# A change to a kernel

A Trainium2 kernel in Tile for eight cores. Each change is traced through the code before it is run; then its result is given, and at the end why.

## The inputs

From the reference program:

~~~python
kernel_name = 'mk_adj_resnorm_d2_adj_64_15752b'
def setup_float32(seed: int = 0):
    np.random.seed(seed)
    _w = jnp.asarray
    def _rec_inputs():
        import jax
        import jax.numpy as jnp
        _gk = jax.random.key(0)
        x = -0.0005207 + 1.001 * jax.random.normal(jax.random.fold_in(_gk, 1), (16, 1024, 64), jnp.float32)
        _w = (1.0 + jnp.arange(1024, dtype=jnp.float32)) ** -0.5
        _w = _w / _w.mean()
        _pij = jnp.clip(0.015625 * _w[:, None] * _w[None, :], 0.0, 1.0)
        _a = jax.random.uniform(jax.random.fold_in(_gk, 2), (1024, 1024)) < _pij
        _a = jnp.logical_or(_a, jnp.swapaxes(_a, -1, -2))
        _a = jnp.logical_or(_a, jnp.eye(1024, dtype=bool))
        _af = _a.astype(jnp.float32)
        _af = _af * jax.random.uniform(jax.random.fold_in(_gk, 3), (1024, 1024), jnp.float32, 0.05, 1)
        adj = _af
        return x, adj
    x, adj = _rec_inputs()
    def _L0_gnn_setup():
        import jax, jax.numpy as jnp
        import numpy as np
        B, N, C_IN, C_OUT = (16, 2048, 64, 64)
        key = jax.random.key(0)
        ks = jax.random.split(key, 7)
        scale = 1.0 / np.sqrt(C_IN)
        return {'x': jax.random.normal(ks[0], (B, N, C_IN), dtype=jnp.float32), 'adj': jax.random.uniform(ks[1], (N, N), dtype=jnp.float32), 'Wq': jax.random.normal(ks[2], (C_OUT, C_IN), dtype=jnp.float32) * scale, 'bq': jax.random.normal(ks[3], (C_OUT,), dtype=jnp.float32) * scale, 'Wk': jax.random.normal(ks[4], (C_OUT, C_IN), dtype=jnp.float32) * scale, 'bk': jax.random.normal(ks[5], (C_OUT,), dtype=jnp.float32) * scale, 'Wv': jax.random.normal(ks[6], (C_OUT, C_IN), dtype=jnp.float32) * scale}
    _L0_gnn_all = _L0_gnn_setup()
    _L0_gnn_in = {k: v for k, v in _L0_gnn_all.items() if k in ('Wq', 'bq', 'Wk', 'bk', 'Wv', )}
    del _L0_gnn_all
    def _L1_gnn_setup():
        import jax, jax.numpy as jnp
        import numpy as np
        B, N, IN_SIZE, K, OUT = (32, 2048, 64, 2, 64)
        NUM_MATRICES = 2 * K + 1
        key = jax.random.key(0)
        k1, k2, k3, k4 = jax.random.split(key, 4)
        inputs_and_state = jax.random.normal(k1, (B, N, IN_SIZE), dtype=jnp.float32)
        support0 = jax.random.uniform(k2, (N, N), dtype=jnp.float32) / N
        support1 = jax.random.uniform(k3, (N, N), dtype=jnp.float32) / N
        fan_in, fan_out = (IN_SIZE * NUM_MATRICES, OUT)
        std = 1.414 * np.sqrt(2.0 / (fan_in + fan_out))
        weight = jax.random.normal(k4, (fan_in, fan_out), dtype=jnp.float32) * std
        bias = jnp.zeros((OUT,), dtype=jnp.float32)
        return {'inputs_and_state': inputs_and_state, 'support0': support0, 'support1': support1, 'weight': weight, 'bias': bias}
    _L1_gnn_all = _L1_gnn_setup()
    _L1_gnn_in = {k: v for k, v in _L1_gnn_all.items() if k in ('weight', 'bias', )}
    del _L1_gnn_all
    return {
        "x": x,
        "adj": adj,
        "L0_gnn_Wq": _L0_gnn_in["Wq"],
        "L0_gnn_bq": _L0_gnn_in["bq"],
        "L0_gnn_Wk": _L0_gnn_in["Wk"],
        "L0_gnn_bk": _L0_gnn_in["bk"],
        "L0_gnn_Wv": _L0_gnn_in["Wv"],
        "L1_gnn_weight": _L1_gnn_in["weight"],
        "L1_gnn_bias": _L1_gnn_in["bias"],
    }
def setup_inputs():
    return {k: jnp.asarray(v).astype(jnp.bfloat16) for k, v in setup_float32(0).items()}
~~~

## The kernel

This version passes the check below.

~~~python
from concourse import mybir
import concourse.bass as bass
from concourse.masks import make_identity
F32 = mybir.dt.float32
BF = mybir.dt.bfloat16
ACT = mybir.ActivationFunctionType
ALU = mybir.AluOpType
AX = mybir.AxisListType
def T(j):
    return 2 * (j % 4) + j // 4
def input_shard_spec():
    return {"x": (("core_a", "core_b", "hbm"), None, None)}
def kernel(tc, ins, outs):
    nc = tc.nc
    x, adj = ins["x"], ins["adj"]
    wq, bq, wk, bk, wv = (ins["L0_gnn_" + k] for k in ("Wq", "bq", "Wk", "bk", "Wv"))
    w1, b1 = ins["L1_gnn_weight"], ins["L1_gnn_bias"]
    out = outs[0]
    with (
        tc.tile_pool(name="const", bufs=1) as cp,
        tc.tile_pool(name="data", bufs=1) as dp,
        tc.tile_pool(name="small", bufs=2) as sp,
        tc.tile_pool(name="psS", bufs=2, space=bass.MemoryType.PSUM) as psS,
        tc.tile_pool(name="psA", bufs=1, space=bass.MemoryType.PSUM) as psA,
        tc.tile_pool(name="psM", bufs=3, space=bass.MemoryType.PSUM) as psM,
    ):
        nc.scalar.preload_act_table_set("natural_log_exp_and_others")
        x_sb = dp.tile([128, 2, 8, 64], BF, name="x_sb")
        wqkv = cp.tile([64, 3, 64], BF, name="wqkv")
        bk_sb = cp.tile([64, 1], BF, name="bk_sb")
        w1_sb = cp.tile([128, 5, 64], BF, name="w1_sb")
        bias_bc = cp.tile([128, 64], BF, name="bias_bc")
        adj_sb = dp.tile([128, 8, 1024], BF, name="adj_sb")
        xv = x.rearrange("b (p t) c -> p b t c", t=8)
        nc.sync.dma_start(out=x_sb[:, 0], in_=xv[:, 0])
        nc.scalar.dma_start(out=wqkv[:, 0, :], in_=wq[:, :])
        nc.scalar.dma_start(out=wqkv[:, 1, :], in_=wk[:, :])
        nc.sync.dma_start(out=x_sb[:, 1], in_=xv[:, 1])
        nc.scalar.dma_start(out=wqkv[:, 2, :], in_=wv[:, :])
        nc.gpsimd.dma_start(out=bk_sb[:, 0:1], in_=bk[:].rearrange("(p f) -> p f", f=1))
        av = adj.rearrange("(p t) m -> p t m", t=8)
        for i in range(4):
            nc.sync.dma_start(out=adj_sb[:, 2 * i : 2 * i + 2], in_=av[:, 2 * i : 2 * i + 2])
        w1v = w1.rearrange("(k c) o -> c k o", c=64)
        nc.gpsimd.dma_start(out=w1_sb[0:64], in_=w1v)
        nc.gpsimd.dma_start(out=w1_sb[64:128], in_=w1v)
        nc.gpsimd.dma_start(out=bias_bc[:], in_=b1[:].rearrange("(f c) -> f c", f=1).broadcast_to([128, 64]))
        ident = cp.tile([128, 128], BF, name="ident")
        make_identity(nc, ident[:])
        cen = cp.tile([128, 128], BF, name="cen")
        nc.vector.memset(cen[:], 0.0)
        nc.vector.memset(cen[0:64, 0:64], -1.0 / 64)
        nc.vector.memset(cen[64:128, 64:128], -1.0 / 64)
        nc.vector.tensor_add(cen[:], cen[:], ident[:])
        onesblk = cp.tile([128, 2], BF, name="onesblk")
        nc.vector.memset(onesblk[:], 0.0)
        nc.vector.memset(onesblk[0:64, 0:1], 1.0 / 64)
        nc.vector.memset(onesblk[64:128, 1:2], 1.0 / 64)
        eps = cp.tile([128, 1], F32, name="eps")
        nc.vector.memset(eps[:], 1e-5)
        wvblk = cp.tile([128, 128], BF, name="wvblk")
        nc.vector.memset(wvblk[:], 0.0)
        w3blk = cp.tile([128, 3, 128], BF, name="w3blk")
        nc.gpsimd.memset(w3blk[:], 0.0)
        wqd = cp.tile([64, 2, 64], BF, name="wqd")
        nc.vector.tensor_copy(wqd[:, 0], wqkv[:, 0])
        nc.vector.tensor_copy(wqd[:, 1], wqkv[:, 0])
        psw = psM.tile([128, 512], F32, name="mm")
        for h in range(2):
            nc.tensor.matmul(psw[64 * h : 64 * h + 64, 0:128], lhsT=wqkv[:, 1], rhs=wqd[:], start=True, stop=True, skip_group_check=True)
            nc.tensor.matmul(psw[64 * h : 64 * h + 64, 128:192], lhsT=wqkv[:, 2], rhs=cen[0:64, 0:64], start=True, stop=True, skip_group_check=True)
        nc.tensor.matmul(psw[:, 192:193], lhsT=wqd[:], rhs=bk_sb[:], start=True, stop=True, skip_group_check=True)
        at = cp.tile([128, 128], BF, name="at")
        nc.vector.tensor_copy(at[:], psw[:, 0:128])
        for h in range(2):
            sl = slice(64 * h, 64 * h + 64)
            nc.vector.tensor_copy(wvblk[sl, sl], psw[sl, 128:192])
        dvec = cp.tile([128, 1], F32, name="dvec")
        nc.vector.tensor_copy(dvec[:], psw[:, 192:193])
        w3 = cp.tile([128, 3, 64], F32, name="w3")
        w24 = cp.tile([128, 64], F32, name="w24")
        nc.gpsimd.tensor_add(w24[:], w1_sb[:, 2], w1_sb[:, 4])
        nc.gpsimd.tensor_add(w3[:, 0], w24[:], w24[:])
        nc.gpsimd.tensor_add(w3[:, 1], w1_sb[:, 1], w1_sb[:, 3])
        nc.gpsimd.tensor_sub(w3[:, 2], w1_sb[:, 0], w24[:])
        for h in range(2):
            sl = slice(64 * h, 64 * h + 64)
            nc.gpsimd.tensor_add(w3[sl, 2], w3[sl, 2], ident[sl, sl])
        w3m = cp.tile([128, 4], F32, name="w3m")
        nc.vector.tensor_reduce(w3m[:, 0:3], w3[:], axis=AX.X, op=ALU.add)
        nc.vector.tensor_reduce(w3m[:, 3:4], bias_bc[:], axis=AX.X, op=ALU.add)
        nc.vector.tensor_scalar_mul(w3m[:], w3m[:], 1.0 / 64)
        for k in range(3):
            for h in range(2):
                sl = slice(64 * h, 64 * h + 64)
                nc.vector.tensor_scalar(w3blk[sl, k, sl], w3[sl, k], w3m[sl, k : k + 1], None, op0=ALU.subtract)
        bias_c = cp.tile([128, 64], F32, name="bias_c")
        nc.vector.tensor_scalar(bias_c[:], bias_bc[:], w3m[:, 3:4], None, op0=ALU.subtract)
        xt, gt = [], []
        v_sb = dp.tile([128, 2, 8, 64], BF, name="v_sb")
        for b in range(2):
            pst = psM.tile([128, 4, 128], BF, name="mm")
            for t in range(4):
                nc.tensor.transpose(pst[:, t, :], x_sb[:, b, 2 * t : 2 * t + 2, :].rearrange("p h c -> p (h c)"), ident[:])
            xt_b = dp.tile([128, 512], BF, name=f"xt{b}")
            nc.vector.tensor_copy(xt_b[:], pst[:].rearrange("a t p -> a (t p)"))
            psg = psS.tile([128, 1024], F32, name="S")
            for h in range(2):
                nc.tensor.matmul(psg[:, 512 * h : 512 * h + 512], lhsT=at[64 * h : 64 * h + 64, :], rhs=xt_b[64 * h : 64 * h + 64, :], start=True, stop=True)
            gt_b = dp.tile([128, 1024], BF, name=f"gt{b}")
            nc.vector.tensor_scalar(gt_b[:, 0:512], psg[:, 0:512], dvec[:, 0:1], None, op0=ALU.add)
            nc.scalar.activation(gt_b[:, 512:1024], psg[:, 512:1024], ACT.Identity, bias=dvec[:, 0:1])
            xt.append(xt_b)
            gt.append(gt_b)
        for b in range(2):
            psv = psM.tile([128, 4, 2, 64], F32, name="mm")
            for t in range(4):
                nc.tensor.matmul(psv[:, t], lhsT=xt[b][:, 128 * t : 128 * t + 128], rhs=wvblk[:], start=True, stop=True, skip_group_check=True)
            nc.vector.tensor_copy(v_sb[:, b].rearrange("p (h t) o -> p t h o", h=2), psv[:])
        negm = cp.tile([128, 2, 8], F32, name="negm")
        ssum = cp.tile([128, 2, 8], F32, name="ssum")
        rsum = cp.tile([128, 2, 8], F32, name="rsum")
        E = dp.tile([128, 2, 8, 1024], BF, name="E")
        adjT = dp.tile([128, 8, 8, 128], BF, name="adjT")
        u_sb = dp.tile([128, 2, 8, 64], F32, name="u_sb")
        us = dp.tile([128, 2, 8, 64], BF, name="us")
        def score(b, tm):
            ps = psS.tile([128, 1024], F32, name="S")
            for h in range(2):
                hs = slice(64 * h, 64 * h + 64)
                nc.tensor.matmul(ps[:, 512 * h : 512 * h + 512], lhsT=gt[b][hs, 128 * tm : 128 * tm + 128], rhs=xt[b][hs, :], start=True, stop=True)
            nc.vector.tensor_reduce(negm[:, b, tm : tm + 1], ps[:], axis=AX.X, op=ALU.max, negate=True)
            nc.scalar.activation(E[:, b, tm, :], ps[:], ACT.Exp, bias=negm[:, b, tm : tm + 1], accum_out=ssum[:, b, tm : tm + 1])
            nc.vector.reciprocal(rsum[:, b, tm : tm + 1], ssum[:, b, tm : tm + 1])
        def adj_transpose(tn):
            pt = psM.tile([128, 8, 128], BF, name="mm")
            for tm in range(8):
                nc.tensor.transpose(pt[:, tm, :], adj_sb[:, T(tn), T(tm)::8], ident[:])
            nc.vector.tensor_copy(adjT[:, :, tn, :], pt[:])
        def u_proj(b):
            pu = psM.tile([128, 8, 64], F32, name="mm")
            for tn in range(8):
                for tm in range(8):
                    nc.tensor.matmul(pu[:, tn], lhsT=adjT[:, tm, tn, :], rhs=v_sb[:, b, tm, :], start=tm == 0, stop=tm == 7, skip_group_check=True)
            nc.scalar.copy(u_sb[:, b], pu[:])
        def attend(b):
            acc = psA.tile([128, 512], F32, name="acc")
            nc.tensor.matmul(acc[:], lhsT=cen[:], rhs=xt[b][:], start=True, stop=False, skip_group_check=True)
            for tm in range(8):
                nc.gpsimd.tensor_scalar(us[:, b, tm], u_sb[:, b, tm], rsum[:, b, tm : tm + 1], None, op0=ALU.mult)
                for h in range(2):
                    nc.tensor.matmul(acc[64 * h : 64 * h + 64, :], lhsT=us[:, b, tm], rhs=E[:, b, tm, 512 * h : 512 * h + 512], start=False, stop=tm == 7, skip_group_check=True)
            return acc
        ob = []
        def tail(b, acc):
            yc = sp.tile([128, 512], BF, name="yc")
            sq = sp.tile([128, 512], BF, name="sq")
            nc.vector.tensor_copy(yc[:], acc[:])
            nc.scalar.activation(sq[:], acc[:], ACT.Square)
            psv = psM.tile([128, 4, 2], F32, name="mm")
            for t in range(4):
                nc.tensor.matmul(psv[:, t], lhsT=sq[:, 128 * t : 128 * t + 128], rhs=onesblk[:], start=True, stop=True, skip_group_check=True)
            lnv = sp.tile([128, 8], F32, name="lnv")
            rstd = sp.tile([128, 4, 2], F32, name="rstd")
            nc.scalar.activation(lnv[:], psv[:].rearrange("p t h -> p (t h)"), ACT.Ln, bias=eps[:, 0:1])
            nc.scalar.activation(rstd[:].rearrange("p t h -> p (t h)"), lnv[:], ACT.Exp, scale=-0.5)
            zs = []
            rb = rstd[:].unsqueeze(3).broadcast_to([128, 4, 2, 64])
            for k in range(3):
                pz = psM.tile([128, 4, 2, 64], F32, name="mm")
                for t in range(4):
                    nc.tensor.matmul(pz[:, t], lhsT=yc[:, 128 * t : 128 * t + 128], rhs=w3blk[:, k], start=True, stop=True, skip_group_check=True)
                z = sp.tile([128, 2, 4, 64], BF if k == 0 else F32, name=f"z{k}")
                nc.vector.tensor_tensor(z[:].rearrange("p h t o -> p t h o"), pz[:], rb, op=ALU.mult)
                zs.append(z)
            z0 = sp.tile([128, 8, 64], BF, name="z0b")
            nc.gpsimd.tensor_tensor(z0[:], zs[2][:].rearrange("p h t o -> p (h t) o"), bias_c[:].unsqueeze(1).broadcast_to([128, 8, 64]), op=ALU.add)
            z2 = zs[0][:].rearrange("p h t o -> p (h t) o")
            z1 = zs[1][:].rearrange("p h t o -> p (h t) o")
            a_sb = sp.tile([128, 8, 64], BF, name="a_sb")
            for g in range(2):
                pa = psM.tile([128, 4, 64], F32, name="mm")
                for i in range(4):
                    for tm in range(8):
                        nc.tensor.matmul(pa[:, i], lhsT=adjT[:, tm, 4 * g + i, :], rhs=z2[:, tm], start=tm == 0, stop=tm == 7, skip_group_check=True)
                nc.vector.tensor_tensor(a_sb[:, 4 * g : 4 * g + 4], pa[:], z1[:, 4 * g : 4 * g + 4], op=ALU.add)
            o_sb = dp.tile([128, 8, 64], BF, name=f"o{b}")
            for g in range(2):
                py = psM.tile([128, 4, 64], F32, name="mm")
                nc.tensor.matmul(py[:], lhsT=ident[:], rhs=z0[:, 4 * g : 4 * g + 4], start=True, stop=False, skip_group_check=True)
                for i in range(4):
                    for tm in range(8):
                        nc.tensor.matmul(py[:, i], lhsT=adjT[:, tm, 4 * g + i, :], rhs=a_sb[:, tm], start=False, stop=tm == 7, skip_group_check=True)
                sq2 = sp.tile([128, 4, 64], F32, name="sq2")
                nc.scalar.activation(sq2[:], py[:], ACT.Square)
                ss = sp.tile([128, 4], F32, name="ss")
                nc.vector.tensor_reduce(ss[:], sq2[:], axis=AX.X, op=ALU.add)
                ln2 = sp.tile([128, 4], F32, name="ln2")
                rs2 = sp.tile([128, 4], F32, name="rs2")
                nc.scalar.activation(ln2[:], ss[:], ACT.Ln, bias=eps[:, 0:1], scale=1.0 / 64)
                nc.scalar.activation(rs2[:], ln2[:], ACT.Exp, scale=-0.5)
                nc.vector.tensor_tensor(o_sb[:].rearrange("p (i h) c -> p h i c", h=2)[:, g], py[:], rs2[:].unsqueeze(2).broadcast_to([128, 4, 64]), op=ALU.mult)
            return o_sb
        for tm in range(8):
            score(0, tm)
            adj_transpose(tm)
        u_proj(0)
        u_proj(1)
        acc0 = attend(0)
        for tm in range(8):
            score(1, tm)
        ob.append(tail(0, acc0))
        acc1 = attend(1)
        ob.append(tail(1, acc1))
        every = [dp.tile([128, 8, 512], BF, name=f"every{b}") for b in range(2)]
        ov = out.rearrange("(r b) (p t) c -> b p r (t c)", b=2, t=8)
        with tc.collective(replica_groups=[list(range(8))], shared_outs=[every[0][:], every[1][:]], sems=2) as cc:
            for b in range(2):
                inc = cc.remote_dma_broadcast_einops(every[b][:], ob[b][:].rearrange("p t c -> p (t c)"), remote_sem=cc.sems[b], repeat="R p f -> S p R f")
                cc.wait_inc(cc.sems[b], 16, acquire=[every[b][:]])
        for b in range(2):
            nc.sync.dma_start(out=ov[b][:, 0:4], in_=every[b][:, 0:4])
            nc.scalar.dma_start(out=ov[b][:, 4:8], in_=every[b][:, 4:8])
~~~

## The check

Each version is built for the chip and then run in the instruction-level simulator with its race detector on. The run must end, and the outputs must be finite and agree with the reference within bounds. A version can fail by a data race, a semaphore race, a deadlock, NaN or inf, wrong values, a read of memory that it has not written, or a refusal by the build. The simulator fills memory that was never written with NaN and refuses most reads of bytes that still belong to an earlier tile. Tile gives a tile its slot at its first write; tiles of one tag take their slots in the order in which the code first writes them, while other ready work may be reordered; a deadlock over slots is found when the kernel is built.

## Change 1, to the kernel above

~~~diff
--- before.py
+++ after.py
@@ -6,16 +6,11 @@
 ACT = mybir.ActivationFunctionType
 ALU = mybir.AluOpType
 AX = mybir.AxisListType
-def T(j):
-    return 2 * (j % 4) + j // 4
 def input_shard_spec():
     return {"x": (("core_a", "core_b", "hbm"), None, None)}
 def kernel(tc, ins, outs):
     nc = tc.nc
-    x, adj = ins["x"], ins["adj"]
-    wq, bq, wk, bk, wv = (ins["L0_gnn_" + k] for k in ("Wq", "bq", "Wk", "bk", "Wv"))
-    w1, b1 = ins["L1_gnn_weight"], ins["L1_gnn_bias"]
-    out = outs[0]
+    E = mybir.EngineType
     with (
         tc.tile_pool(name="const", bufs=1) as cp,
         tc.tile_pool(name="data", bufs=1) as dp,
@@ -24,200 +19,264 @@
         tc.tile_pool(name="psA", bufs=1, space=bass.MemoryType.PSUM) as psA,
         tc.tile_pool(name="psM", bufs=3, space=bass.MemoryType.PSUM) as psM,
     ):
-        nc.scalar.preload_act_table_set("natural_log_exp_and_others")
-        x_sb = dp.tile([128, 2, 8, 64], BF, name="x_sb")
-        wqkv = cp.tile([64, 3, 64], BF, name="wqkv")
-        bk_sb = cp.tile([64, 1], BF, name="bk_sb")
-        w1_sb = cp.tile([128, 5, 64], BF, name="w1_sb")
-        bias_bc = cp.tile([128, 64], BF, name="bias_bc")
-        adj_sb = dp.tile([128, 8, 1024], BF, name="adj_sb")
-        xv = x.rearrange("b (p t) c -> p b t c", t=8)
-        nc.sync.dma_start(out=x_sb[:, 0], in_=xv[:, 0])
-        nc.scalar.dma_start(out=wqkv[:, 0, :], in_=wq[:, :])
-        nc.scalar.dma_start(out=wqkv[:, 1, :], in_=wk[:, :])
-        nc.sync.dma_start(out=x_sb[:, 1], in_=xv[:, 1])
-        nc.scalar.dma_start(out=wqkv[:, 2, :], in_=wv[:, :])
-        nc.gpsimd.dma_start(out=bk_sb[:, 0:1], in_=bk[:].rearrange("(p f) -> p f", f=1))
-        av = adj.rearrange("(p t) m -> p t m", t=8)
+        adjT = dp.tile([128, 8, 8, 128], BF, name="adjT")
+        every = [dp.tile([128, 8, 512], BF, name=f"every{b}") for b in range(2)]
+        with (
+            tc.collective(replica_groups=[list(range(8))], shared_outs=[adjT[:], every[0][:], every[1][:]], sems=3) as cc,
+            tc.manual_schedule(engines={E.PE, E.DVE, E.Activation}),
+        ):
+            body(tc, ins, outs, cc, cp, dp, sp, psS, psA, psM, adjT, every)
+def body(tc, ins, outs, cc, cp, dp, sp, psS, psA, psM, adjT, every):
+    nc = tc.nc
+    x, adj = ins["x"], ins["adj"]
+    wq, wk, bk, wv = (ins["L0_gnn_" + k] for k in ("Wq", "Wk", "bk", "Wv"))
+    w1, b1 = ins["L1_gnn_weight"], ins["L1_gnn_bias"]
+    out = outs[0]
+    ident = cp.tile([128, 128], BF, name="ident")
+    make_identity(nc, ident[:])
+    x_sb = dp.tile([128, 2, 8, 64], BF, name="x_sb")
+    wqk = cp.tile([64, 3, 64], BF, name="wqk")
+    bk_sb = cp.tile([64, 1], BF, name="bk_sb")
+    w1_sb = cp.tile([128, 5, 64], BF, name="w1_sb")
+    bias_bc = cp.tile([128, 64], BF, name="bias_bc")
+    adj_sb = dp.tile([128, 1024], BF, name="adj_sb")
+    xv = x.rearrange("b (p t) c -> p b t c", t=8)
+    nc.sync.dma_start(out=x_sb[:, 0], in_=xv[:, 0])
+    nc.scalar.dma_start(out=wqk[:, 0, :], in_=wq[:, :])
+    nc.scalar.dma_start(out=wqk[:, 1, :], in_=wk[:, :])
+    nc.sync.dma_start(out=bk_sb[:, 0:1], in_=bk[:].rearrange("(p f) -> p f", f=1))
+    pid = nc.sync.partition_id()
+    nc.sync.dma_start(out=adj_sb[:], in_=adj.rearrange("(p t) m -> p t m", t=8)[:, bass.ds(pid, 1), :].rearrange("p t m -> p (t m)"))
+    nc.sync.dma_start(out=wqk[:, 2, :], in_=wv[:, :])
+    nc.sync.dma_start(out=x_sb[:, 1], in_=xv[:, 1])
+    nc.scalar.preload_act_table_set("natural_log_exp_and_others")
+    w1v = w1.rearrange("(k c) o -> c k o", c=64)
+    nc.gpsimd.dma_start(out=w1_sb[0:64], in_=w1v)
+    nc.gpsimd.dma_start(out=w1_sb[64:128], in_=w1v)
+    nc.gpsimd.dma_start(out=bias_bc[:], in_=b1[:].rearrange("(f c) -> f c", f=1).broadcast_to([128, 64]))
+    cen = cp.tile([128, 128], BF, name="cen")
+    nc.vector.memset(cen[:], 0.0)
+    nc.vector.memset(cen[0:64, 0:64], -1.0 / 64)
+    nc.vector.memset(cen[64:128, 64:128], -1.0 / 64)
+    onesblk = cp.tile([128, 2], BF, name="onesblk")
+    nc.vector.memset(onesblk[:], 0.0)
+    nc.vector.memset(onesblk[0:64, 0:1], 1.0 / 64)
+    nc.vector.memset(onesblk[64:128, 1:2], 1.0 / 64)
+    eps = cp.tile([128, 1], F32, name="eps")
+    nc.vector.memset(eps[:], 1e-5)
+    wvblk = cp.tile([128, 128], BF, name="wvblk")
+    nc.vector.memset(wvblk[:], 0.0)
+    w3blk = cp.tile([128, 3, 128], BF, name="w3blk")
+    nc.vector.memset(w3blk[:], 0.0)
+    nc.vector.tensor_add(cen[:], cen[:], ident[:])
+    at = cp.tile([128, 128], BF, name="at")
+    dvec = cp.tile([128, 1], F32, name="dvec")
+    xt = [dp.tile([128, 512], BF, name=f"xt{b}") for b in range(2)]
+    gt = [dp.tile([128, 1024], BF, name=f"gt{b}") for b in range(2)]
+    v_sb = dp.tile([128, 8, 2, 64], BF, name="v_sb")
+    negm = cp.tile([128, 2, 8], F32, name="negm")
+    ssum = cp.tile([128, 2, 8], F32, name="ssum")
+    rsum = cp.tile([128, 2, 8], F32, name="rsum")
+    Ex = dp.tile([128, 2, 8, 1024], BF, name="Ex")
+    us = dp.tile([128, 2, 8, 64], BF, name="us")
+    u1 = dp.tile([128, 8, 64], F32, name="u1")
+    def transpose_x(b):
+        pst = psM.tile([128, 4, 128], BF, name="mm")
         for i in range(4):
-            nc.sync.dma_start(out=adj_sb[:, 2 * i : 2 * i + 2], in_=av[:, 2 * i : 2 * i + 2])
-        w1v = w1.rearrange("(k c) o -> c k o", c=64)
-        nc.gpsimd.dma_start(out=w1_sb[0:64], in_=w1v)
-        nc.gpsimd.dma_start(out=w1_sb[64:128], in_=w1v)
-        nc.gpsimd.dma_start(out=bias_bc[:], in_=b1[:].rearrange("(f c) -> f c", f=1).broadcast_to([128, 64]))
-        ident = cp.tile([128, 128], BF, name="ident")
-        make_identity(nc, ident[:])
-        cen = cp.tile([128, 128], BF, name="cen")
-        nc.vector.memset(cen[:], 0.0)
-        nc.vector.memset(cen[0:64, 0:64], -1.0 / 64)
-        nc.vector.memset(cen[64:128, 64:128], -1.0 / 64)
-        nc.vector.tensor_add(cen[:], cen[:], ident[:])
-        onesblk = cp.tile([128, 2], BF, name="onesblk")
-        nc.vector.memset(onesblk[:], 0.0)
-        nc.vector.memset(onesblk[0:64, 0:1], 1.0 / 64)
-        nc.vector.memset(onesblk[64:128, 1:2], 1.0 / 64)
-        eps = cp.tile([128, 1], F32, name="eps")
-        nc.vector.memset(eps[:], 1e-5)
-        wvblk = cp.tile([128, 128], BF, name="wvblk")
-        nc.vector.memset(wvblk[:], 0.0)
-        w3blk = cp.tile([128, 3, 128], BF, name="w3blk")
-        nc.gpsimd.memset(w3blk[:], 0.0)
-        wqd = cp.tile([64, 2, 64], BF, name="wqd")
-        nc.vector.tensor_copy(wqd[:, 0], wqkv[:, 0])
-        nc.vector.tensor_copy(wqd[:, 1], wqkv[:, 0])
-        psw = psM.tile([128, 512], F32, name="mm")
-        for h in range(2):
-            nc.tensor.matmul(psw[64 * h : 64 * h + 64, 0:128], lhsT=wqkv[:, 1], rhs=wqd[:], start=True, stop=True, skip_group_check=True)
-            nc.tensor.matmul(psw[64 * h : 64 * h + 64, 128:192], lhsT=wqkv[:, 2], rhs=cen[0:64, 0:64], start=True, stop=True, skip_group_check=True)
-        nc.tensor.matmul(psw[:, 192:193], lhsT=wqd[:], rhs=bk_sb[:], start=True, stop=True, skip_group_check=True)
-        at = cp.tile([128, 128], BF, name="at")
-        nc.vector.tensor_copy(at[:], psw[:, 0:128])
-        for h in range(2):
-            sl = slice(64 * h, 64 * h + 64)
-            nc.vector.tensor_copy(wvblk[sl, sl], psw[sl, 128:192])
-        dvec = cp.tile([128, 1], F32, name="dvec")
-        nc.vector.tensor_copy(dvec[:], psw[:, 192:193])
-        w3 = cp.tile([128, 3, 64], F32, name="w3")
-        w24 = cp.tile([128, 64], F32, name="w24")
-        nc.gpsimd.tensor_add(w24[:], w1_sb[:, 2], w1_sb[:, 4])
-        nc.gpsimd.tensor_add(w3[:, 0], w24[:], w24[:])
-        nc.gpsimd.tensor_add(w3[:, 1], w1_sb[:, 1], w1_sb[:, 3])
-        nc.gpsimd.tensor_sub(w3[:, 2], w1_sb[:, 0], w24[:])
-        for h in range(2):
-            sl = slice(64 * h, 64 * h + 64)
-            nc.gpsimd.tensor_add(w3[sl, 2], w3[sl, 2], ident[sl, sl])
-        w3m = cp.tile([128, 4], F32, name="w3m")
-        nc.vector.tensor_reduce(w3m[:, 0:3], w3[:], axis=AX.X, op=ALU.add)
-        nc.vector.tensor_reduce(w3m[:, 3:4], bias_bc[:], axis=AX.X, op=ALU.add)
-        nc.vector.tensor_scalar_mul(w3m[:], w3m[:], 1.0 / 64)
+            nc.tensor.transpose(pst[:, i, :], x_sb[:, b, 2 * i : 2 * i + 2, :].rearrange("p h c -> p (h c)"), ident[:])
+        nc.vector.tensor_copy(xt[b][:], pst[:].rearrange("a t p -> a (t p)"))
+    def g_proj(b):
+        for h in range(2):
+            psg = psM.tile([128, 512], F32, name="mm")
+            nc.tensor.matmul(psg[:], lhsT=at[64 * h : 64 * h + 64, :], rhs=xt[b][64 * h : 64 * h + 64, :], start=True, stop=True)
+            if h == 0 and b == 0:
+                nc.vector.tensor_scalar(gt[b][:, 0:512], psg[:], dvec[:, 0:1], None, op0=ALU.add)
+            else:
+                nc.scalar.activation(gt[b][:, 512 * h : 512 * h + 512], psg[:], ACT.Identity, bias=dvec[:, 0:1])
+    def v_proj(b):
+        psv = psM.tile([128, 8, 64], F32, name="mm")
+        for i in range(4):
+            nc.tensor.matmul(psv[:, 2 * i : 2 * i + 2], lhsT=xt[b][:, 128 * i : 128 * i + 128], rhs=wvblk[:], start=True, stop=True, skip_group_check=True)
+        nc.scalar.copy(v_sb[:, :, b], psv[:])
+    S = {}
+    def s_mm(b, t):
+        S[b, t] = ps = psS.tile([128, 1024], F32, name="S")
+        col = 512 * (t % 2) + 128 * (t // 2)
+        for h in range(2):
+            hs = slice(64 * h, 64 * h + 64)
+            nc.tensor.matmul(ps[:, 512 * h : 512 * h + 512], lhsT=gt[b][hs, col : col + 128], rhs=xt[b][hs, :], start=True, stop=True)
+    def s_max(b, t):
+        nc.vector.tensor_reduce(negm[:, b, t : t + 1], S[b, t][:], axis=AX.X, op=ALU.max, negate=True)
+    def s_exp(b, t):
+        nc.scalar.activation(Ex[:, b, t, :], S[b, t][:], ACT.Exp, bias=negm[:, b, t : t + 1], accum_out=ssum[:, b, t : t + 1])
+    def score(b, t):
+        s_mm(b, t)
+        s_max(b, t)
+        s_exp(b, t)
+    transpose_x(0)
+    psw = psM.tile([128, 512], F32, name="mm")
+    for h in range(2):
+        hs = slice(64 * h, 64 * h + 64)
+        nc.tensor.matmul(psw[hs, 0:128], lhsT=wqk[:, 1], rhs=wqk[:, 0].unsqueeze(1).broadcast_to([64, 2, 64]), start=True, stop=True, skip_group_check=True)
+    nc.scalar.copy(at[:], psw[:, 0:128])
+    for h in range(2):
+        hs = slice(64 * h, 64 * h + 64)
+        nc.tensor.matmul(psw[hs, 192:193], lhsT=wqk[:, 0], rhs=bk_sb[:], start=True, stop=True, skip_group_check=True)
+    nc.vector.tensor_copy(dvec[:], psw[:, 192:193])
+    g_proj(0)
+    s_mm(0, 0)
+    s_max(0, 0)
+    s_exp(0, 0)
+    s_mm(0, 1)
+    pt = psM.tile([128, 8, 128], BF, name="mm")
+    for tm in range(8):
+        nc.tensor.transpose(pt[:, tm, :], adj_sb[:, tm::8], ident[:])
+    slot = dp.tile([128, 1024], BF, name="slot")
+    nc.vector.tensor_copy(slot[:], pt[:].rearrange("m t n -> m (t n)"))
+    inc = cc.remote_dma_broadcast_einops(adjT[:].rearrange("m r t n -> m r (t n)"), slot[:], remote_sem=cc.sems[0], repeat="R p f -> S p R f")
+    cc.wait_inc(cc.sems[0], inc, acquire=[adjT[:]])
+    s_max(0, 1)
+    s_exp(0, 1)
+    score(0, 2)
+    transpose_x(1)
+    score(0, 3)
+    psw2 = psM.tile([128, 512], F32, name="mm")
+    for h in range(2):
+        hs = slice(64 * h, 64 * h + 64)
+        nc.tensor.matmul(psw2[hs, 0:64], lhsT=wqk[:, 2], rhs=cen[0:64, 0:64], start=True, stop=True, skip_group_check=True)
+        nc.vector.tensor_copy(wvblk[hs, hs], psw2[hs, 0:64])
+    g_proj(1)
+    score(0, 4)
+    v_proj(0)
+    v_proj(1)
+    score(0, 5)
+    w3 = cp.tile([128, 3, 64], F32, name="w3")
+    w24 = cp.tile([128, 64], F32, name="w24")
+    nc.gpsimd.tensor_add(w24[:], w1_sb[:, 2], w1_sb[:, 4])
+    nc.gpsimd.tensor_add(w3[:, 0], w24[:], w24[:])
+    nc.gpsimd.tensor_add(w3[:, 1], w1_sb[:, 1], w1_sb[:, 3])
+    nc.gpsimd.tensor_sub(w3[:, 2], w1_sb[:, 0], w24[:])
+    for h in range(2):
+        hs = slice(64 * h, 64 * h + 64)
+        nc.gpsimd.tensor_add(w3[hs, 2], w3[hs, 2], ident[hs, hs])
+    w3m = cp.tile([128, 4], F32, name="w3m")
+    nc.vector.tensor_reduce(w3m[:, 0:3], w3[:], axis=AX.X, op=ALU.add)
+    nc.vector.tensor_reduce(w3m[:, 3:4], bias_bc[:], axis=AX.X, op=ALU.add)
+    nc.vector.tensor_scalar_mul(w3m[:], w3m[:], 1.0 / 64)
+    for k in range(3):
+        for h in range(2):
+            hs = slice(64 * h, 64 * h + 64)
+            nc.gpsimd.tensor_scalar(w3blk[hs, k, hs], w3[hs, k], w3m[hs, k : k + 1], None, op0=ALU.subtract)
+    bias_c = cp.tile([128, 64], F32, name="bias_c")
+    nc.gpsimd.tensor_scalar(bias_c[:], bias_bc[:], w3m[:, 3:4], None, op0=ALU.subtract)
+    ob = [dp.tile([128, 8, 64], BF, name=f"o{b}") for b in range(2)]
+    acc = [None, None]
+    def u_proj(half):
+        pu = psM.tile([128, 4, 2, 64], F32, name="mm")
+        for k in range(4):
+            for tm in range(8):
+                nc.tensor.matmul(pu[:, k], lhsT=adjT[:, 4 * half + k, tm, :], rhs=v_sb[:, tm], start=tm == 0, stop=tm == 7, skip_group_check=True)
+        ts = slice(4 * half, 4 * half + 4)
+        nc.vector.tensor_tensor(us[:, 0, ts], pu[:, :, 0], rsum[:, 0, ts].unsqueeze(2).broadcast_to([128, 4, 64]), op=ALU.mult)
+        nc.scalar.copy(u1[:, ts], pu[:, :, 1])
+    def attend_mm(b, t):
+        if t == 0:
+            acc[b] = psA.tile([128, 512], F32, name="acc")
+            nc.tensor.matmul(acc[b][:], lhsT=cen[:], rhs=xt[b][:], start=True, stop=False, skip_group_check=True)
+        for h in range(2):
+            nc.tensor.matmul(acc[b][64 * h : 64 * h + 64, :], lhsT=us[:, b, t], rhs=Ex[:, b, t, 512 * h : 512 * h + 512], start=False, stop=t == 7, skip_group_check=True)
+    def tail(b):
+        a = acc[b]
+        yc = sp.tile([128, 512], BF, name="yc")
+        sq = sp.tile([128, 512], BF, name="sq")
+        nc.vector.tensor_copy(yc[:], a[:])
+        nc.scalar.activation(sq[:], a[:], ACT.Square)
+        yield
+        psv = psM.tile([128, 8], F32, name="mm")
+        for i in range(4):
+            nc.tensor.matmul(psv[:, 2 * i : 2 * i + 2], lhsT=sq[:, 128 * i : 128 * i + 128], rhs=onesblk[:], start=True, stop=True, skip_group_check=True)
+        lnv = sp.tile([128, 8], F32, name="lnv")
+        rstd = sp.tile([128, 8], F32, name="rstd")
+        nc.scalar.activation(lnv[:], psv[:], ACT.Ln, bias=eps[:, 0:1])
+        nc.scalar.activation(rstd[:], lnv[:], ACT.Exp, scale=-0.5)
+        rb = rstd[:].unsqueeze(2).broadcast_to([128, 8, 64])
+        zs = []
         for k in range(3):
-            for h in range(2):
-                sl = slice(64 * h, 64 * h + 64)
-                nc.vector.tensor_scalar(w3blk[sl, k, sl], w3[sl, k], w3m[sl, k : k + 1], None, op0=ALU.subtract)
-        bias_c = cp.tile([128, 64], F32, name="bias_c")
-        nc.vector.tensor_scalar(bias_c[:], bias_bc[:], w3m[:, 3:4], None, op0=ALU.subtract)
-        xt, gt = [], []
-        v_sb = dp.tile([128, 2, 8, 64], BF, name="v_sb")
-        for b in range(2):
-            pst = psM.tile([128, 4, 128], BF, name="mm")
-            for t in range(4):
-                nc.tensor.transpose(pst[:, t, :], x_sb[:, b, 2 * t : 2 * t + 2, :].rearrange("p h c -> p (h c)"), ident[:])
-            xt_b = dp.tile([128, 512], BF, name=f"xt{b}")
-            nc.vector.tensor_copy(xt_b[:], pst[:].rearrange("a t p -> a (t p)"))
-            psg = psS.tile([128, 1024], F32, name="S")
-            for h in range(2):
-                nc.tensor.matmul(psg[:, 512 * h : 512 * h + 512], lhsT=at[64 * h : 64 * h + 64, :], rhs=xt_b[64 * h : 64 * h + 64, :], start=True, stop=True)
-            gt_b = dp.tile([128, 1024], BF, name=f"gt{b}")
-            nc.vector.tensor_scalar(gt_b[:, 0:512], psg[:, 0:512], dvec[:, 0:1], None, op0=ALU.add)
-            nc.scalar.activation(gt_b[:, 512:1024], psg[:, 512:1024], ACT.Identity, bias=dvec[:, 0:1])
-            xt.append(xt_b)
-            gt.append(gt_b)
-        for b in range(2):
-            psv = psM.tile([128, 4, 2, 64], F32, name="mm")
-            for t in range(4):
-                nc.tensor.matmul(psv[:, t], lhsT=xt[b][:, 128 * t : 128 * t + 128], rhs=wvblk[:], start=True, stop=True, skip_group_check=True)
-            nc.vector.tensor_copy(v_sb[:, b].rearrange("p (h t) o -> p t h o", h=2), psv[:])
-        negm = cp.tile([128, 2, 8], F32, name="negm")
-        ssum = cp.tile([128, 2, 8], F32, name="ssum")
-        rsum = cp.tile([128, 2, 8], F32, name="rsum")
-        E = dp.tile([128, 2, 8, 1024], BF, name="E")
-        adjT = dp.tile([128, 8, 8, 128], BF, name="adjT")
-        u_sb = dp.tile([128, 2, 8, 64], F32, name="u_sb")
-        us = dp.tile([128, 2, 8, 64], BF, name="us")
-        def score(b, tm):
-            ps = psS.tile([128, 1024], F32, name="S")
-            for h in range(2):
-                hs = slice(64 * h, 64 * h + 64)
-                nc.tensor.matmul(ps[:, 512 * h : 512 * h + 512], lhsT=gt[b][hs, 128 * tm : 128 * tm + 128], rhs=xt[b][hs, :], start=True, stop=True)
-            nc.vector.tensor_reduce(negm[:, b, tm : tm + 1], ps[:], axis=AX.X, op=ALU.max, negate=True)
-            nc.scalar.activation(E[:, b, tm, :], ps[:], ACT.Exp, bias=negm[:, b, tm : tm + 1], accum_out=ssum[:, b, tm : tm + 1])
-            nc.vector.reciprocal(rsum[:, b, tm : tm + 1], ssum[:, b, tm : tm + 1])
-        def adj_transpose(tn):
-            pt = psM.tile([128, 8, 128], BF, name="mm")
-            for tm in range(8):
-                nc.tensor.transpose(pt[:, tm, :], adj_sb[:, T(tn), T(tm)::8], ident[:])
-            nc.vector.tensor_copy(adjT[:, :, tn, :], pt[:])
-        def u_proj(b):
-            pu = psM.tile([128, 8, 64], F32, name="mm")
-            for tn in range(8):
+            pz = psM.tile([128, 8, 64], F32, name="mm")
+            for i in range(4):
+                nc.tensor.matmul(pz[:, 2 * i : 2 * i + 2], lhsT=yc[:, 128 * i : 128 * i + 128], rhs=w3blk[:, k], start=True, stop=True, skip_group_check=True)
+            z = sp.tile([128, 8, 64], BF if k == 0 else F32, name=f"z{k}")
+            nc.vector.tensor_tensor(z[:], pz[:], rb, op=ALU.mult)
+            zs.append(z)
+            yield
+        z2, z1, z0f = zs
+        z0 = sp.tile([128, 8, 64], BF, name="z0b")
+        nc.gpsimd.tensor_tensor(z0[:], z0f[:], bias_c[:].unsqueeze(1).broadcast_to([128, 8, 64]), op=ALU.add)
+        a_sb = sp.tile([128, 8, 64], BF, name="a_sb")
+        for g in range(2):
+            pa = psM.tile([128, 4, 64], F32, name="mm")
+            for k in range(4):
                 for tm in range(8):
-                    nc.tensor.matmul(pu[:, tn], lhsT=adjT[:, tm, tn, :], rhs=v_sb[:, b, tm, :], start=tm == 0, stop=tm == 7, skip_group_check=True)
-            nc.scalar.copy(u_sb[:, b], pu[:])
-        def attend(b):
-            acc = psA.tile([128, 512], F32, name="acc")
-            nc.tensor.matmul(acc[:], lhsT=cen[:], rhs=xt[b][:], start=True, stop=False, skip_group_check=True)
-            for tm in range(8):
-                nc.gpsimd.tensor_scalar(us[:, b, tm], u_sb[:, b, tm], rsum[:, b, tm : tm + 1], None, op0=ALU.mult)
-                for h in range(2):
-                    nc.tensor.matmul(acc[64 * h : 64 * h + 64, :], lhsT=us[:, b, tm], rhs=E[:, b, tm, 512 * h : 512 * h + 512], start=False, stop=tm == 7, skip_group_check=True)
-            return acc
-        ob = []
-        def tail(b, acc):
-            yc = sp.tile([128, 512], BF, name="yc")
-            sq = sp.tile([128, 512], BF, name="sq")
-            nc.vector.tensor_copy(yc[:], acc[:])
-            nc.scalar.activation(sq[:], acc[:], ACT.Square)
-            psv = psM.tile([128, 4, 2], F32, name="mm")
-            for t in range(4):
-                nc.tensor.matmul(psv[:, t], lhsT=sq[:, 128 * t : 128 * t + 128], rhs=onesblk[:], start=True, stop=True, skip_group_check=True)
-            lnv = sp.tile([128, 8], F32, name="lnv")
-            rstd = sp.tile([128, 4, 2], F32, name="rstd")
-            nc.scalar.activation(lnv[:], psv[:].rearrange("p t h -> p (t h)"), ACT.Ln, bias=eps[:, 0:1])
-            nc.scalar.activation(rstd[:].rearrange("p t h -> p (t h)"), lnv[:], ACT.Exp, scale=-0.5)
-            zs = []
-            rb = rstd[:].unsqueeze(3).broadcast_to([128, 4, 2, 64])
-            for k in range(3):
-                pz = psM.tile([128, 4, 2, 64], F32, name="mm")
-                for t in range(4):
-                    nc.tensor.matmul(pz[:, t], lhsT=yc[:, 128 * t : 128 * t + 128], rhs=w3blk[:, k], start=True, stop=True, skip_group_check=True)
-                z = sp.tile([128, 2, 4, 64], BF if k == 0 else F32, name=f"z{k}")
-                nc.vector.tensor_tensor(z[:].rearrange("p h t o -> p t h o"), pz[:], rb, op=ALU.mult)
-                zs.append(z)
-            z0 = sp.tile([128, 8, 64], BF, name="z0b")
-            nc.gpsimd.tensor_tensor(z0[:], zs[2][:].rearrange("p h t o -> p (h t) o"), bias_c[:].unsqueeze(1).broadcast_to([128, 8, 64]), op=ALU.add)
-            z2 = zs[0][:].rearrange("p h t o -> p (h t) o")
-            z1 = zs[1][:].rearrange("p h t o -> p (h t) o")
-            a_sb = sp.tile([128, 8, 64], BF, name="a_sb")
-            for g in range(2):
-                pa = psM.tile([128, 4, 64], F32, name="mm")
-                for i in range(4):
-                    for tm in range(8):
-                        nc.tensor.matmul(pa[:, i], lhsT=adjT[:, tm, 4 * g + i, :], rhs=z2[:, tm], start=tm == 0, stop=tm == 7, skip_group_check=True)
-                nc.vector.tensor_tensor(a_sb[:, 4 * g : 4 * g + 4], pa[:], z1[:, 4 * g : 4 * g + 4], op=ALU.add)
-            o_sb = dp.tile([128, 8, 64], BF, name=f"o{b}")
-            for g in range(2):
-                py = psM.tile([128, 4, 64], F32, name="mm")
-                nc.tensor.matmul(py[:], lhsT=ident[:], rhs=z0[:, 4 * g : 4 * g + 4], start=True, stop=False, skip_group_check=True)
-                for i in range(4):
-                    for tm in range(8):
-                        nc.tensor.matmul(py[:, i], lhsT=adjT[:, tm, 4 * g + i, :], rhs=a_sb[:, tm], start=False, stop=tm == 7, skip_group_check=True)
-                sq2 = sp.tile([128, 4, 64], F32, name="sq2")
-                nc.scalar.activation(sq2[:], py[:], ACT.Square)
-                ss = sp.tile([128, 4], F32, name="ss")
-                nc.vector.tensor_reduce(ss[:], sq2[:], axis=AX.X, op=ALU.add)
-                ln2 = sp.tile([128, 4], F32, name="ln2")
-                rs2 = sp.tile([128, 4], F32, name="rs2")
-                nc.scalar.activation(ln2[:], ss[:], ACT.Ln, bias=eps[:, 0:1], scale=1.0 / 64)
-                nc.scalar.activation(rs2[:], ln2[:], ACT.Exp, scale=-0.5)
-                nc.vector.tensor_tensor(o_sb[:].rearrange("p (i h) c -> p h i c", h=2)[:, g], py[:], rs2[:].unsqueeze(2).broadcast_to([128, 4, 64]), op=ALU.mult)
-            return o_sb
-        for tm in range(8):
-            score(0, tm)
-            adj_transpose(tm)
-        u_proj(0)
-        u_proj(1)
-        acc0 = attend(0)
-        for tm in range(8):
-            score(1, tm)
-        ob.append(tail(0, acc0))
-        acc1 = attend(1)
-        ob.append(tail(1, acc1))
-        every = [dp.tile([128, 8, 512], BF, name=f"every{b}") for b in range(2)]
-        ov = out.rearrange("(r b) (p t) c -> b p r (t c)", b=2, t=8)
-        with tc.collective(replica_groups=[list(range(8))], shared_outs=[every[0][:], every[1][:]], sems=2) as cc:
-            for b in range(2):
-                inc = cc.remote_dma_broadcast_einops(every[b][:], ob[b][:].rearrange("p t c -> p (t c)"), remote_sem=cc.sems[b], repeat="R p f -> S p R f")
-                cc.wait_inc(cc.sems[b], 16, acquire=[every[b][:]])
-        for b in range(2):
-            nc.sync.dma_start(out=ov[b][:, 0:4], in_=every[b][:, 0:4])
-            nc.scalar.dma_start(out=ov[b][:, 4:8], in_=every[b][:, 4:8])
+                    nc.tensor.matmul(pa[:, k], lhsT=adjT[:, 4 * g + k, tm, :], rhs=z2[:, tm], start=tm == 0, stop=tm == 7, skip_group_check=True)
+            nc.vector.tensor_tensor(a_sb[:, 4 * g : 4 * g + 4], pa[:], z1[:, 4 * g : 4 * g + 4], op=ALU.add)
+            yield
+        for g in range(2):
+            py = psM.tile([128, 4, 64], F32, name="mm")
+            nc.tensor.matmul(py[:], lhsT=ident[:], rhs=z0[:, 4 * g : 4 * g + 4], start=True, stop=False, skip_group_check=True)
+            for k in range(4):
+                for tm in range(8):
+                    nc.tensor.matmul(py[:, k], lhsT=adjT[:, 4 * g + k, tm, :], rhs=a_sb[:, tm], start=False, stop=tm == 7, skip_group_check=True)
+            sq2 = sp.tile([128, 4, 64], F32, name="sq2")
+            nc.scalar.activation(sq2[:], py[:], ACT.Square)
+            ss = sp.tile([128, 4], F32, name="ss")
+            nc.vector.tensor_reduce(ss[:], sq2[:], axis=AX.X, op=ALU.add)
+            ln2 = sp.tile([128, 4], F32, name="ln2")
+            rs2 = sp.tile([128, 4], F32, name="rs2")
+            nc.scalar.activation(ln2[:], ss[:], ACT.Ln, bias=eps[:, 0:1], scale=1.0 / 64)
+            nc.scalar.activation(rs2[:], ln2[:], ACT.Exp, scale=-0.5)
+            nc.vector.tensor_tensor(ob[b][:, 4 * g : 4 * g + 4], py[:], rs2[:].unsqueeze(2).broadcast_to([128, 4, 64]), op=ALU.mult)
+            send(b, g)
+            yield
+    ov = out.rearrange("(r b) (p t) c -> b p r (t c)", b=2, t=8)
+    def send(b, g):
+        if g == 0:
+            return
+        inc = cc.remote_dma_broadcast_einops(every[b][:], ob[b][:].rearrange("p t c -> p (t c)"), remote_sem=cc.sems[1 + b], repeat="R p f -> S p R f")
+        cc.wait_inc(cc.sems[1 + b], inc, acquire=[every[b][:]])
+    score(0, 6)
+    score(0, 7)
+    score(1, 0)
+    nc.vector.reciprocal(rsum[:, 0], ssum[:, 0])
+    score(1, 1)
+    u_proj(0)
+    score(1, 2)
+    u_proj(1)
+    for t in range(4):
+        attend_mm(0, t)
+    score(1, 3)
+    for t in range(4, 8):
+        attend_mm(0, t)
+    t0 = tail(0)
+    next(t0)
+    score(1, 4)
+    next(t0)
+    next(t0)
+    score(1, 5)
+    next(t0)
+    next(t0)
+    score(1, 6)
+    next(t0)
+    next(t0)
+    score(1, 7)
+    for t in range(7):
+        nc.gpsimd.tensor_scalar(us[:, 1, t], u1[:, t], ssum[:, 1, t : t + 1], None, op0=ALU.divide)
+        attend_mm(1, t)
+    nc.vector.tensor_scalar(us[:, 1, 7], u1[:, 7], ssum[:, 1, 7:8], None, op0=ALU.divide)
+    attend_mm(1, 7)
+    for _ in t0:
+        pass
+    for _ in tail(1):
+        pass
+    for b in range(2):
+        nc.sync.dma_start(out=ov[b][:, 0:4], in_=every[b][:, 0:4])
+        nc.scalar.dma_start(out=ov[b][:, 4:8], in_=every[b][:, 4:8])
~~~

### Trace

1. Hunks in order.
- `T(j)` goes; tiles are indexed by natural t. `E` becomes the engine-type enum, and the exp tile becomes `Ex`.
- `adjT` and `every` are made up front. One `tc.collective` with three semaphores wraps the body, and `tc.manual_schedule` fixes the PE, DVE and Activation order.
- `adj_sb` shrinks to [128,1024], one row class per core chosen by `pid`. Its transposes go to `slot`, which is broadcast into `adjT` on `sems[0]`.
- `wqd` goes, replaced by a broadcast rhs and two half matmuls for `dvec`.
- `psg` moves from psS to psM halves. `v_sb` becomes [128,8,2,64].
- `u_proj` computes both batches per half; `us` for b=1 uses divide.
- `tail` is a generator interleaved with `score(1, .)`. Outputs go on `sems[1+b]`.

2. Are names and index order consistent? `xt` column 128i+p on partition half h is node 8p+2i+h, from the transpose of `x_sb[:, b, 2*i : 2*i+2]`. `col = 512*(t%2) + 128*(t//2)`: t=0 gives 0, t=3 gives 640 (h=1, i=1), t=7 gives 896 (h=1, i=3). All pick node 8p+t. `psv[:, 2*i : 2*i+2]` receives (h,o), so `v_sb[:, t, b]` is natural, and `psv` in the tail, `rstd`, `pz` and `z` follow the same 2i+h order.

3. Does `adjT` mean the same matrix? On core r, `adj_sb[p]` is row 8p+r. `pt[:, tm, :]` transposes columns tm::8, so partition q is m=8q+tm and column p is n=8p+r. After the broadcast, `adjT[:, r, tm, :]` holds (m, n). The consumers read `adjT[:, 4*half+k, tm, :]` with `v_sb[:, tm]`, and `adjT[:, 4*g+k, tm, :]` with `z2[:, tm]` and `a_sb[:, tm]`: output class first, contracted class second. This agrees, provided the rank in `R` equals `partition_id()`. The group is `list(range(8))`, identity order; the lines that define the numbering are not printed.

4. Weights. `psw[hs,0:128]` is Wk^T[Wq|Wq] through `wqk[:, 0].unsqueeze(1).broadcast_to([64, 2, 64])`, a stride-zero free dimension on the moving operand, 128 columns. `psw[hs,192:193]` is Wq^T bk on each half, so all 128 rows read by the `dvec` copy are written. Does its start flag harm `at`? The Trainium skill's PSUM page says the flag clears bits and not data, and `at` was copied earlier anyway. `wvblk` is zeroed before its two diagonal blocks are filled. `bq` was unused before as well.

5. PSUM space: psS is 2 tiles of 4096 bytes, four banks; psA one; psM three; eight in all. `pt` is 8*128*2 = 2048 bytes, one bank. `pu` is 4*2*64*4 = 2048 bytes.

6. Can a fixed engine order close a cycle over psM's three slots? Writes in order: `pst` slot 0, `psw` 1, `psg` 2, `psg` 0, `pt` 1, `pst` 2, `psw2` 0, `psg` 1, `psg` 2, `psv` 0, `psv` 1.
- The second `psg` waits for the xt0 copy, first on DVE after setup.
- `pt` waits for the `dvec` copy, which precedes gt and `s_max(0,0)` on DVE.
- `pst` for b=1 waits for the DVE add on gt0, already earlier.
- `psg` in slot 1 waits for the `slot` copy, earlier on DVE than `s_max(0,1)`.

Every release stands earlier in the code than the write that needs it, so no backward edge appears here.

7. psS: `s_mm(0,2)` needs the exp of (0,0); `s_mm(0,1)` takes the second slot. In the middle, `s_mm(1,0)` needs exp(0,6), which Activation issues earlier. The last, `s_mm(1,7)`, needs exp(1,5), issued before the fourth `next(t0)`. Closed by `score` writing mm, max, exp in that order.

8. The generator's seven explicit `next(t0)` calls: yc/sq; psv plus k=0; k=1; k=2; pa g=0; pa g=1; py g=0. The remaining loop does py g=1 and `send(0,1)`. Only `score` (psS), `attend_mm` (psA) and the `us` scalings for b=1 (no PSUM) run between pieces, and every psM tile is evacuated before its yield. Is `acc[1]` written over `acc[0]`? The last readers of `acc[0]`, yc and sq, are in the first piece, before `attend_mm(1,0)`.

9. Softmax sums. `reciprocal(rsum[:, 0], ssum[:, 0])` follows exps (0,0) to (0,7); all eight columns are written. `rsum[:, 1]` is never written, but is it read? b=1 uses `ssum[:, 1, t : t+1]` with divide, so no. Each us(1,t) stands after score(1,7). For t=0..6 GpSimd writes `us`, for t=7 VectorE; all operands are SBUF, with a float32 pointer scalar. The skill states no limit against divide in this op for either engine; its VectorE page names a divide ALU operation, while its GpSimd text does not list one. A small residual risk.

10. Accumulation flags. Each `pu[:, k]` group runs tm=0..7 to its stop before the next start in the bank, so cleared bits do not hurt a finished group. `py` starts once over 256 columns and then adds 32 products with start false. `acc` starts over the full 128x512. No two groups are open together.

11. GpSimd and PSUM: `w3blk`, `bias_c`, `z0` and `us` are all in SBUF, so no illegal operand. `us[:, 0, ts]` takes one PSUM input and an SBUF broadcast.

12. Communication. Each core's send reads only `slot`, which needs x, weights, `ident` and its own adj row class; none of these needs a peer's data. So all eight cores reach send 0. PE blocks at `u_proj(0)` until `wait_inc(cc.sems[0], inc, acquire=[adjT[:]])`. Even if that wait sits on the GpSimd queue ahead of the `w3` adds, it resolves without them. Sends 1 and 2 follow the same argument: no core's send b waits for a peer's later send.

13. Is `inc` equal to the former 16? The old code had `inc = cc.remote_dma_broadcast_einops(...)`, unused, and waited on 16. The new waits use the returned value; the call's body is not printed. Each semaphore carries one broadcast from each core and one wait; if `inc` is the total of all eight, no different increments can meet that wait. `send` returns at g=0, so there is one per batch, after both halves of `ob[b]` are written.

14. Outputs: `ov[b]` reads `every[b]` after its acquire, now inside the collective. `every[b][:, r]` is (t c) per p, and `ob[b]` is natural t, matching `(p t) c`. The earlier `(i h)` rearrangement is correctly absent. `adj_sb`, `wqk` and `x_sb` are fully loaded. No DMA transpose is used, so the remote-write hazard with crossbar transposes does not apply.

15. Weighing: no definite fault was found. The riskiest access is the peers' write into `adjT` followed by PE reads; `cc.wait_inc(cc.sems[0], inc, acquire=[adjT[:]])` closes it. The remaining doubts are divide on GpSimd, the dynamic `bass.ds(pid, 1)` slice, and rank numbering, all resting on unseen builder lines. The forecast is a pass.

Verdict before the run: it passes the check (chance of passing: 77 in 100).

### Result

The version was refused by the build.

~~~text
AssertionError: tensor_scalar on nc.gpsimd: op0=divide and op1=bypass must each be one of bypass, add, subtract, mult, max, min, is_equal, is_gt, is_ge, is_le, is_lt, the Pool engine's TENSOR_SCALAR op set (neuron-cc: NCC_IXCG966 "Instruction engine check failed (Pool)"; a bit-vector op pair is a Vector-engine-only form there, NCC_IBIR766). not_equal and the bit-vector ops run on nc.vector.tensor_scalar; divide, pow, mod and abs_max on neither engine's tensor_scalar
~~~

## Trying a fix

The message refuses op0=divide (op1=bypass) in a `tensor_scalar` on `nc.gpsimd` and adds that divide runs on neither engine's `tensor_scalar`. The change introduced it in `nc.gpsimd.tensor_scalar(us[:, 1, t], u1[:, t], ssum[:, 1, t : t + 1], None, op0=ALU.divide)`, and repeated it for column 7 on `nc.vector`. Moving the seven GpSimd calls to VectorE would therefore not help. Step 9 only voiced a doubt. The repair must supply 1/ssum and a listed operation. `rsum[:, 1]` is already allocated and unused. After `score(1, 7)` all eight columns of `ssum[:, 1]` are written, so one VectorE reciprocal there serves eight multiplications. This is the form that batch 0 and the passing kernel use, and each product keeps its engine.

~~~diff
--- before.py
+++ after.py
@@ -269,8 +269,9 @@
     next(t0)
     score(1, 7)
+    nc.vector.reciprocal(rsum[:, 1], ssum[:, 1])
     for t in range(7):
-        nc.gpsimd.tensor_scalar(us[:, 1, t], u1[:, t], ssum[:, 1, t : t + 1], None, op0=ALU.divide)
+        nc.gpsimd.tensor_scalar(us[:, 1, t], u1[:, t], rsum[:, 1, t : t + 1], None, op0=ALU.mult)
         attend_mm(1, t)
-    nc.vector.tensor_scalar(us[:, 1, 7], u1[:, 7], ssum[:, 1, 7:8], None, op0=ALU.divide)
+    nc.vector.tensor_scalar(us[:, 1, 7], u1[:, 7], rsum[:, 1, 7:8], None, op0=ALU.mult)
     attend_mm(1, 7)
     for _ in t0:
~~~

Both divides disappear, and mult is in the printed set. The reciprocal stands after the last exp in code order, so the fixed DVE order gains no backward wait: the column 7 operation already waited there for `ssum[:, 1, 7:8]`. No tile is added. The build stopped early, so a later refusal, a deadlock in the fixed order or a fault in the adjT exchange may still be hidden. A pass is more likely than not. Chance of passing: 74 in 100.

The patched version passed the check.

The pass confirms that reciprocal and `mult` on VectorE and GpSimd are accepted and that the schedule and the adjT exchange hold in the simulator; the patched version was not run on a chip. The patch cures the fault for the check. All seven GpSimd scalings now wait for the exp of (1, 7), where column t needed only its own sum.

## Why change 1 failed

The deciding rule comes from the build message: an op that exists elsewhere on an engine is usable in `tensor_scalar` only if it belongs to that instruction's own set. Shapes, memories and dtypes play no part. Before the change, `score` formed `rsum` by `nc.vector.reciprocal` and `attend` scaled with `op0=ALU.mult`, so no quotient was asked of `tensor_scalar`.

On a chip. The build refuses this version, so no program exists and nothing reaches a chip.

The trace in hindsight. Step 9 reached the right lines and closed them wrongly. It took the absence of a rule it knew of as permission and called the rest "A small residual risk". It also leaned on the VectorE page's divide ALU operation; the Trainium skill's VectorE page gives that as what `Reciprocal` runs on slices 0-1, which does not make `divide` an op of `tensor_scalar`. The printed diff gave the warning: the change brought in `ALU.divide` on two engines, with no other use of it anywhere.

Step 12 treats the `wait_inc` as something that may sit on the GpSimd queue. By default it executes nothing; later accesses to the acquired buffers on this core wait. Its conclusion stands.

Step 15 said "no definite fault was found", though one was there. It listed divide on GpSimd among its doubts, left out the VectorE one, and ranked the remote write riskier. The pass of the patched version settles, for the check, its other two doubts: the dynamic slice and the rank numbering hold.

To carry over. When a change gives a `tensor_scalar` a new `op0` or `op1`, or moves it to another engine, check its ops against the op set of the issuing engine's `tensor_scalar`. `divide` is in neither the GpSimd nor the VectorE set.
